# A change to a kernel

A Trainium2 kernel in Tile. Each change is traced through the code before it is run; then its result is given, and at the end why.

## The inputs

The reference program's inputs, by name, type and shape:

~~~text
x: float32 [8, 256, 512]
ctx_2048: float32 [8, 256, 512]
L0_xattn_ssm_kernel: float32 [32, 512]
L0_xattn_D: float32 [32]
L0_ffn_w1: float32 [2048, 512]
L0_ffn_b1: float32 [2048]
L0_ffn_w2: float32 [512, 2048]
L0_ffn_b2: float32 [512]
L1_xattn_context_lens: int32 [1]
L1_xattn_Wq: float32 [512, 512]
L1_xattn_bq: float32 [512]
L1_xattn_gq: float32 [512]
L1_xattn_Wk: float32 [512, 512]
L1_xattn_bk: float32 [512]
L1_xattn_gk: float32 [512]
L1_xattn_Wv: float32 [512, 512]
L1_xattn_bv: float32 [512]
L1_xattn_Wk_img: float32 [512, 512]
L1_xattn_bk_img: float32 [512]
L1_xattn_gk_img: float32 [512]
L1_xattn_Wv_img: float32 [512, 512]
L1_xattn_bv_img: float32 [512]
L1_xattn_Wo: float32 [512, 512]
L1_xattn_bo: float32 [512]
L1_ffn_wa: float32 [512, 16]
L1_ffn_rg: float32 [16, 512, 256]
L1_ffn_rgb: float32 [16, 256]
L1_ffn_rw1: float32 [16, 512, 256]
L1_ffn_rb1: float32 [16, 256]
L1_ffn_rw2: float32 [16, 256, 512]
L1_ffn_rb2: float32 [16, 512]
L1_ffn_sg: float32 [2, 512, 256]
L1_ffn_sgb: float32 [2, 256]
L1_ffn_sw1: float32 [2, 512, 256]
L1_ffn_sb1: float32 [2, 256]
L1_ffn_sw2: float32 [2, 256, 512]
L1_ffn_sb2: float32 [2, 512]
~~~

## The kernel

This version passes the check below. Parts that the changes do not touch are left out, as marked.

~~~python
from contextlib import ExitStack, contextmanager
import concourse.bass as bass
import concourse.tile as tile
from concourse import mybir
from concourse.masks import make_identity
from concourse._compat import with_exitstack
F32 = mybir.dt.float32
BF16 = mybir.dt.bfloat16
AF = mybir.ActivationFunctionType
ALU = mybir.AluOpType
AX = mybir.AxisListType
PSUM = bass.MemoryType.PSUM
DRAM = bass.MemoryType.DRAM
P = 128
B, S, D = 8, 256, 512
DC = D // P
NT = B * S
H, HD = 32, 8
EXT = 12
PAIRS = 36
YSTEP = 64
FF = 2048
# ... lines 23 to 32 left out
LN_EPS = 1e-5
# ... lines 34 to 37 left out
def view(t, offset, dims):
    return bass.AP(tensor=t.tensor, offset=t.offset + offset, ap=[list(t.ap[0])] + dims)
# ... lines 40 to 42 left out
    first = len(block.bb.instructions)
# ... lines 44 to 58 left out
def tile_kernel(ctx: ExitStack, tc: tile.TileContext, a: dict, out: bass.AP):
    nc = tc.nc
    const = ctx.enter_context(tc.tile_pool(name="const", bufs=1))
    stat = ctx.enter_context(tc.tile_pool(name="stat", bufs=6))
# ... lines 63 to 73 left out
    ln_eps, ln_eps2 = column(LN_EPS, "ln_eps"), column(LN_EPS * LN_EPS, "ln_eps2")
# ... lines 75 to 82 left out
    xs = const.tile([P, 2, B, D], F32, name="xs")
    xv = a["x"].rearrange("(b h p) d -> p h b d", p=P, h=2)
    def load_rows(h):
        for b in range(B):
            nc.sync.dma_start(xs[:, h, b, :], xv[:, h, b, :])
# ... lines 88 to 116 left out
    def moments(tiles, name):
        mv = stat.tile([P, len(tiles), 2], F32, tag="mv", name=f"{name}_mv")
        for i, t in enumerate(tiles):
            moment(mv[:, i, :], t, f"{name}{i}")
        return mv
    def transposed(pool, src, name, tag, chunks=range(DC)):
        ps = pool.tile([P, DC, P], F32, tag=tag, name=name)
        for at, c in enumerate(chunks):
# ... lines 125 to 131 left out
    psA = tc.tile_pool(name="psA", bufs=2, space=PSUM)
    pp = psA.__enter__()
    class Ternary:
# ... lines 135 to 140 left out
        def load(self, i):
            raw = fp.tile([P, FF], F32, tag="big", bufs=4, name=f"{self.name}_raw{i}")
            k = self.wT.shape[0] // self.n
            nc.scalar.dma_start(
                raw.rearrange("p (j f) -> p j f", f=self.wT.shape[1]),
                self.wT[i * k : (i + 1) * k, :].rearrange("(j p) f -> p j f", p=P),
            )
            self.raws.append(raw)
# ... lines 149 to 157 left out
        def scales(self):
            name = self.name
            tot = pp.tile([P, 1], F32, tag="tr", name=f"{name}_tot")
# ... lines 161 to 202 left out
    def root(ve, name):
# ... lines 204 to 212 left out
    class Pair:
        def __init__(self, g):
            half, b0 = g // 4, 2 * (g % 4)
            self.nm, self.g = f"f{g}", g
            self.T = [xs[:, half, b0 + i, :] for i in range(2)]
        def moments(self):
            self.mv = moments(self.T, self.nm)
            self.factor()
        def factor(self):
            ve = stat.tile([P, 2], F32, tag="rs_ve", name=self.nm + "a_ve")
            affine(ve, self.mv[:, :, 1], 1.0 + LN_EPS, ln_eps2)
            self.r = root(ve, self.nm + "a")
        def rounded(self):
            nm, xc = self.nm, fp.tile([P, 2, D], F32, tag="xc", bufs=2, name=self.nm + "_xc")
            self.xc = xc
            for i in range(2):
                nc.vector.tensor_scalar(
                    xc[:, i, :], self.T[i], self.mv[:, i, 0:1], None, ALU.subtract
# ... lines 231 to 238 left out
        def gradually(self):
            nm = self.nm
            self.mv = stat.tile([P, 2, 2], F32, tag="mv", name=nm + "_mv")
            for i in range(2):
                moment(self.mv[:, i, :], self.T[i], f"{nm}{i}")
                yield
            nmean = stat.tile([P, 2], F32, tag="nmr", bufs=2, name=nm + "_nm")
            times(nmean, self.mv[:, :, 0], -1.0)
# ... lines 247 to 249 left out
            for i in range(2):
                nc.scalar.activation(
                    self.xc[:, i, :], self.T[i], AF.Identity, bias=nmean[:, i : i + 1]
# ... lines 253 to 286 left out
        def turn_x(self):
            nm = self.nm
            self.xq = []
            for i in range(2):
                ps = transposed(pp, self.xc[:, i, :], f"{nm}_xT{i}", "tr")
                xq = fp.tile([P, DC, P], BF16, tag="xq", bufs=2, name=f"{nm}_xq{i}")
                nc.scalar.activation(xq, ps, AF.Identity, bias=nmagic)
                self.xq.append(xq)
        def turn_u(self):
            nm = self.nm
            ps = pp.tile([P, 2, P], F32, tag="tr", name=nm + "_uT")
# ... lines 298 to 300 left out
            nc.scalar.copy(self.ub, ps)
            self.hs = []
            for i in range(2):
                k = (2 * self.g + i) % 6
                pool, bufs = (fp, 4) if k < 4 else (fm, 2)
                self.hs.append(pool.tile([P, FF], F32, tag="big", bufs=bufs, name=f"{nm}_h{i}"))
            self.hsum = stat.tile([P, 2, 2], F32, tag="hsum", name=nm + "_hsum")
        def hidden(self, i, half):
            hp = pp.tile([P, FF // 2], F32, tag="conv", name=f"{self.nm}_hp{i}{half}")
# ... lines 310 to 344 left out
        def scales(self):
            nm = self.nm
            ve = stat.tile([P, 2], F32, tag="rs_ve", name=nm + "h_ve")
            affine(ve, self.hss, 1.0 / FF, ln_eps)
            self.rh = root(ve, nm + "h")
        def rounded_back(self):
            nm = self.nm
            qh, ah, _ = quant_scales(self.hmax, self.rh, nm + "hq")
# ... lines 353 to 357 left out
                )
            self.hq = [None, None]
        def turn_back(self, i, f):
            if f == 0:
                self.hq[i] = fp.tile([P, FC, P], BF16, tag="hq", bufs=2, name=f"{self.nm}_hq{i}")
            ps = transposed(pp, self.hs[i][:, f * D : (f + 1) * D], f"{self.nm}_hT{i}{f}", "tr")
            nc.scalar.activation(
                self.hq[i][:, f * DC : (f + 1) * DC, :], ps, AF.Identity, bias=nmagic
            )
        def back(self, i):
            op = pp.tile([P, D], F32, tag="mm", bufs=2, name=f"{self.nm}_op{i}")
            for c in range(FC):
                nc.tensor.matmul(
                    op, lhsT=self.hq[i][:, c, :], rhs=w2q[:, c, :], start=(c == 0), stop=(c == FC - 1)
                )
            self.op = op
        def update(self, i):
            T = self.T[i]
            nc.vector.scalar_tensor_tensor(T, self.op, self.s2[:, i : i + 1], T, ALU.mult, ALU.add)
            nc.gpsimd.tensor_tensor(T, T, b2b, ALU.add)
    dpool = ctx.enter_context(tc.tile_pool(name="dram", bufs=1, space=DRAM))
    xd = dpool.tile([XROWS, D], F32, name="xd")
    yd = dpool.tile([XROWS + P, D], F32, name="yd")
    blank = const.tile([P, P], F32, name="blank")
    nc.gpsimd.memset(blank, 0.0)
    fill = lambda: nc.sync.dma_start(
        xd.rearrange("(p j) (c q) -> p (j c) q", p=P, q=P),
        blank.unsqueeze(1).to_broadcast([P, XROWS // P * DC, P]),
    )
    mix = tc.tile_pool(name="mix", bufs=2, side="right")
    mp = mix.__enter__()
    kp = fp.tile([H, 640], F32, tag="big", bufs=4, name="kp")
    nc.vector.memset(kp, 0.0)
    nc.scalar.dma_start(kp[:, P - 1 : P - 1 + D], a["ssm_kernel"])
    dcol = mp.tile([H, 1], F32, bufs=1, name="dcol")
    nc.scalar.dma_start(dcol, a["D"])
    G = 2
    A = DC * B
    kgs = fp.tile([P, 2, A, G * HD], F32, tag="xc", bufs=2, name="kgs")
    def load_group(g):
        kg = kgs[:, g % 2, :, :]
        queue = nc.sync if g else nc.scalar
        queue.dma_start(kg, a["ctxG"][g].rearrange("p (a n) -> p a n", n=G * HD))
        return kg
    kg0 = load_group(0)
    loads = in_order(tc, ("SP",))
    loads.__enter__()
    load_rows(0)
    nc.vector.tensor_tensor(kp[:, P - 1 : P], kp[:, P - 1 : P], dcol, ALU.add)
    kpd = dpool.tile([H, 640], F32, name="kpd")
    nc.scalar.dma_start(kpd, kp)
    nc.scalar.activation(stat.tile([P, 1], F32, tag="first", bufs=1, name="first"), zero, AF.Sqrt, bias=zero)
    qT = mp.tile([P, DC, NT], F32, bufs=1, name="qT")
    xns = fp.tile([P, 2, D], F32, tag="xc", bufs=2, name="xns")
    PERM = [0, 3, 1, 2]
    def turned(xn, nm, t0):
        ps = transposed(pp, xn, nm, "tr", PERM)
        return lambda copy: copy(qT[:, :, t0 : t0 + P], ps)
    def minus_mean(mv, r, n, name):
        nmr = stat.tile([P, n], F32, tag="nmr", bufs=2, name=name)
        nc.vector.scalar_tensor_tensor(nmr, mv[:, :, 0], -1.0, r, ALU.mult, ALU.mult)
        return nmr
    def first_norm():
        by_act, by_dve = (
            fp.tile([P, 4, D], F32, tag="big", bufs=4, name=f"xn0_{q}") for q in range(2)
        )
        mv = stat.tile([P, B, 2], F32, tag="mv0", bufs=1, name="ln0_mv")
        for b in range(B):
# ... lines 426 to 450 stand in the diff
            moment(mv[:, b, :], xs[:, 1, b, :], f"ln1_{b}")
            if b < B - 1:
                yield
        rest = rsqrt(mv[:, :, 1], ln_eps, B, "ln1")
        yield
        r = rest()
        nmr = minus_mean(mv, r, B, "ln1_nmr")
        for b in range(0, B + 2, 2):
            if b:
                for i in (b - 2, b - 1):
                    turned(xns[:, i % 2, :], f"q1_{i}", i * S + P)(nc.scalar.copy)
            if b < B:
                for i in (b, b + 1):
                    nc.scalar.activation(
                        xns[:, i % 2, :], xs[:, 1, i, :], AF.Identity,
                        bias=nmr[:, i : i + 1], scale=r[:, i : i + 1],
                    )
            yield
    def mixed(half):
        for b in range(B):
            t0 = b * S + half * P
            ps = pp.tile([P, D], F32, tag="tr", name=f"mix{b}_{half}")
            for c in range(DC):
                nc.tensor.transpose(
                    ps[:, c * P : (c + 1) * P], qT[:, PERM.index(c), t0 : t0 + P], ident
                )
            nc.vector.tensor_tensor(xs[:, half, b, :], xs[:, half, b, :], ps, ALU.add)
            yield
    qTv = qT.rearrange("p c (b n) -> p (c b) n", n=S)
    def wrap(dst, src, second=nc.scalar.copy):
        src = src.rearrange("p a (h i) -> p a h i", i=HD)
        nc.scalar.copy(dst[:, :, :, 0:HD], src)
        second(dst[:, :, :, HD:EXT], src[:, :, :, 0 : EXT - HD])
    late = []
    for n in range(2):
        t = mp.tile([P, A, 3, 11], F32, bufs=1, name=f"late{n}")
        nc.gpsimd.memset(t, 0.0)
        late.append(t)
    def pairs_of(g, kg):
        kx = mp.tile([P, DC * B, G, EXT], F32, tag="kx", name=f"kx{g}")
        wrap(kx, kg)
        kv = mp.tile([P, A * G, PAIRS], F32, tag="kv", name=f"kv{g}")
        nc.gpsimd.tensor_tensor(
            view(kv, 0, [[PAIRS, A * G], [HD, 4], [1, HD]]),
            view(kx, 0, [[EXT, A * G], [0, 4], [1, HD]]),
            view(kx, 0, [[EXT, A * G], [1, 4], [1, HD]]),
            ALU.mult,
        )
        nc.gpsimd.tensor_tensor(
            kv[:, :, 32:36],
            view(kx, 0, [[EXT, A * G], [1, 4]]),
            view(kx, 4, [[EXT, A * G], [1, 4]]),
            ALU.mult,
        )
        return kv
    def rows_of(g, second=nc.scalar.copy):
        qx = mp.tile([P, DC * B, G, EXT], F32, tag="qx", name=f"qx{g}")
        wrap(qx, qTv[:, :, g * G * HD : (g + 1) * G * HD], second)
        return qx
    def group(g):
        return pairs_of(g, load_group(g) if g > 1 else kg1), rows_of(g)
    def sums(h, wl, wh, c1):
        nc.vector.tensor_tensor(wh, wl[:, :, 0:2, :], wh, ALU.add)
        nc.vector.tensor_tensor(wl[:, :, 2, :], wl[:, :, 2, :], wh[:, :, 0, :], ALU.add)
        nc.vector.tensor_tensor(wh[:, :, 1, :], wl[:, :, 2, :], wh[:, :, 1, :], ALU.add)
    def finish(h, wl, wh, c1):
        nc.vector.tensor_tensor(
            qTv[:, :, h * HD : (h + 1) * HD], wh[:, :, 1, :], c1[:, :, 0:HD], ALU.add
        )
    tps = []
    def load_filter():
        h = len(tps)
        if h < H:
            tps.append(mp.tile([P, D], F32, tag="tp", bufs=3, name=f"tp{h}"))
            row = kpd[h : h + 1, :]
# ... lines 526 to 553 stand in the diff
                view(wc, l2 * A2 * 33 + 1, [[33, A2], [12, 3], [1, HD]]),
                view(y, HD, [[YSTEP, A2], [HD, 3], [1, HD]]),
                view(qx, q0, [[G * EXT, A2], [0, 3], [1, HD]]),
                ALU.mult,
            )
            for d, w in ((0, wl[:, at, 0:2, :]), (2, wh[:, at, :, :])):
                nc.vector.tensor_tensor(
                    w,
                    view(y, d * HD, [[YSTEP, A2], [HD, 2], [1, HD]]),
                    view(qx, q0 + d, [[G * EXT, A2], [1, 2], [1, HD]]),
                    ALU.mult,
                )
            nc.vector.tensor_tensor(
                view(wl, l2 * A2 * 24 + 16, [[24, A2], [4, 2], [1, 4]]),
                view(y, 32, [[YSTEP, A2], [0, 2], [1, 4]]),
                view(qx, q0 + 4, [[G * EXT, A2], [4, 2], [1, 4]]),
                ALU.mult,
            )
            if l2 == 0:
                between()
        if unfinished:
            finish(*unfinished)
        c1 = mp.tile([P, A, 11], F32, bufs=1, tag="c1", name=f"c1_{h}")
        nc.gpsimd.tensor_tensor(c1, wc[:, :, 0, :], wc[:, :, 1, :], ALU.add)
        nc.gpsimd.tensor_tensor(c1, c1, wc[:, :, 2, :], ALU.add)
        nc.gpsimd.tensor_tensor(c1[:, :, 0:3], c1[:, :, 0:3], c1[:, :, 8:11], ALU.add)
        return h, wl, wh, c1
# ... lines 581 to 593 stand in the diff
    norm1, mixed0, bias_rows = second_norm(), mixed(0), bias_parts()
    ahead = [p.gradually() for p in pairs[:2]]
    def between():
        if unfinished:
            sums(*unfinished)
        if 1 <= h <= 13:
            next(norm1)
        elif 17 <= h <= 24:
            next(mixed0)
        elif h > 24:
            next(ahead[0], None)
        for _ in range((0, 1, 3)[max(h - H + 3, 0)]):
            next(ahead[1])
    for g in range(H // G):
        kv, qx = following
        for hh in range(G):
# ... lines 610 to 616 stand in the diff
                (w1t if g == 3 else w2t).total()
        if g in (1, 2):
            w1t.sum(2 * g - 2)
            w1t.sum(2 * g - 1)
        elif g == 3:
            w1t.scales()
        elif g == 5:
            tc.keep_in_program_order(nc.scalar.preload_act_table_set("gelu_and_others"))
        elif g in (6, 7, 8, 9):
            w1t.round(len(w2t.raws))
            w2t.load(len(w2t.raws))
        elif g == 11:
            w2t.scales()
        elif 11 < g < 15:
            w2t.round(g - 12)
            if g == 14:
                w2t.round(3)
        if g in (8, 9):
            w2t.sum(g - 8)
        elif g == 10:
            w2t.sum(2)
            w2t.sum(3)
            nc.scalar.dma_start(b2b, a["w2b"].partition_broadcast(P))
        if g in (9, 10, 12):
            next(bias_rows, None)
    sums(*unfinished)
    finish(*unfinished)
    mixed1 = mixed(1)
    NTT = 2 * B
    wa = const.tile([P, DC, 32], F32, name="wa")
    nc.gpsimd.memset(wa, 0.0)
    nc.sync.dma_start(wa[:, :, 0:E], a["wa"].rearrange("(c p) e -> p c e", p=P))
    gb = const.tile([P, SH + E, EC], F32, name="gb")
    nc.sync.dma_start(gb, a["gb"])
    eb1 = const.tile([P, SH + E, EC], F32, name="eb1")
    nc.sync.dma_start(eb1, a["eb1"])
    sel = const.tile([P, E], F32, name="sel")
    nc.gpsimd.tensor_tensor(sel, ident[:, 0:E], ident[:, 32 : 32 + E], ALU.add)
    nc.gpsimd.tensor_tensor(sel, sel, ident[:, 64 : 64 + E], ALU.add)
    nc.gpsimd.tensor_tensor(sel, sel, ident[:, 96 : 96 + E], ALU.add)
    dmv = const.tile([P, NTT, 2], F32, name="dmv")
    dr = const.tile([P, NTT], F32, name="dr")
    class Root:
        def __init__(self, v, k, eps, name):
            self.name = name
            self.ve = stat.tile([P, 2], F32, tag="rs_ve", name=f"{name}_ve")
            affine(self.ve, v, k, eps)
        def log(self):
            s = stat.tile([P, 2], F32, tag="rs_s", name=f"{self.name}_s")
            self.r0 = stat.tile([P, 2], F32, tag="rs_r0", name=f"{self.name}_r0")
            nc.scalar.activation(s, self.ve, AF.Ln, bias=zero)
            nc.scalar.activation(self.r0, s, AF.Exp, bias=zero, scale=-0.5)
        def newton(self):
            return newton(self.ve, self.r0, 2, self.name)
    def squares(pool, nm, i, pre, ss):
        junk = pool.tile([P, D], F32, tag="junk", name=f"{nm}_junk{i}")
        nc.scalar.activation(
            junk, pre[:, i, :], AF.Square, bias=zero, accum_out=ss[:, i : i + 1]
        )
    def head_major(pool, psum, nm, pre, gain):
        dst = pool.tile([P, DC, S], F32, tag=nm[:2], name=nm + "_T")
        for i in range(2):
            ps = transposed(psum, pre[:, i, :], f"{nm}_tr{i}", "tr")
            half = dst[:, :, i * P : (i + 1) * P]
            if gain is None:
                nc.scalar.copy(half, ps)
            else:
                nc.vector.tensor_tensor(
                    half, ps, gain.unsqueeze(2).to_broadcast([P, DC, P]), ALU.mult
                )
        return dst
    gqk = const.tile([P, DC], F32, name="gqk")
    def project(psum, nm, lT, w, i):
        t = psum.tile([P, D], F32, tag="mm", name=f"{nm}_mm{i}")
        for c in range(DC):
            nc.tensor.matmul(
                t, lhsT=lT[:, c, i * P : (i + 1) * P], rhs=w[:, c, :],
                start=(c == 0), stop=(c == DC - 1),
            )
        return t
    class Batch:
# ... lines 698 to 703 stand in the diff
            r = root.newton()
            for i in range(2):
                nc.vector.tensor_scalar(pre[:, i, :], pre[:, i, :], r[:, i : i + 1], None, ALU.mult)
# ... lines 707 to 719 stand in the diff
                    self.xn.append(self.qpool.tile([P, D], F32, tag="xn", name=f"cxn{b}{i}"))
                    nc.vector.tensor_scalar(
                        self.xn[i], T[i], self.mv[:, i, 0:1], r[:, i : i + 1],
                        ALU.subtract, ALU.mult,
                    )
            if k in (2, 4):
                self.scaled(self.root, self.pre)
                self.done = self.pre
            if k in (0, 1):
# ... lines 729 to 737 stand in the diff
                if k == 2:
                    self.qpre, self.qss = self.columns("q")
                self.biased("q", self.xT, self.qpre, self.qss, k - 2)
            if k == 3:
                self.pre = self.qpre
            if k in (4, 5):
                if k == 4:
                    self.v = self.kpool.tile([P, 2, D], F32, tag="v", name=f"v{b}")
                nc.vector.tensor_tensor(
                    self.v[:, k - 4, :], project(self.psum, f"v{b}", self.cx, wsb["Wv"], k - 4), wsb["bv"], ALU.add
                )
        def biased(self, n, lT, pre, ss, i):
            nc.vector.tensor_tensor(
                pre[:, i, :], project(self.psum, f"{n}{self.b}", lT, wsb["W" + n], i), wsb["b" + n], ALU.add
            )
            self.to_square = (f"{n}{self.b}", i, pre, ss)
        def end(self, k):
            b = self.b
            self.turned(k)
            if k < 4:
                squares(self.kpool, *self.to_square)
            if k in (1, 3):
                ss = self.kss if k == 1 else self.qss
                self.root = Root(ss, 1.0 / D, rms_eps, f"{'kq'[k // 2]}{b}")
        def turned(self, k):
            b = self.b
            if k == 1:
                self.xT = self.qpool.tile([P, DC, S], F32, tag="xT", name=f"xT{b}")
                for i in range(2):
                    ps = transposed(self.psum, self.xn[i], f"xTp{b}{i}", "tr")
                    nc.scalar.copy(self.xT[:, :, i * P : (i + 1) * P], ps)
            if k == 3:
                self.kT = head_major(self.kpool, self.psum, f"kT{b}", self.done, None)
            if k == 5:
                self.qT = head_major(self.qpool, self.psum, f"qT{b}", self.done, gqk)
    def more_mixed():
        for _ in range(2):
            next(mixed1)
    one, two, three = pairs[:3]
    one.turn_x()
    one.turn_u()
    one.hidden(0, 0)
    for _ in ahead[1]:
        pass
    more_mixed()
    one.hidden(0, 1)
    more_mixed()
    one.hidden(1, 0)
    more_mixed()
    one.hidden(1, 1)
    more_mixed()
    mix.__exit__(None, None, None)
    aw = tc.tile_pool(name="aw", bufs=1, side="right")
    awp = aw.__enter__()
    wsb = {}
    for n in ("Wk", "Wv", "Wq", "Wo"):
        wsb[n] = awp.tile([P, DC, D], F32, name=f"{n}_sb")
        nc.sync.dma_start(wsb[n], a[n].rearrange("(c p) f -> p c f", p=P))
    for n in ("bk", "bv", "bq", "bo"):
        wsb[n] = awp.tile([P, D], F32, name=f"{n}_sb")
        nc.sync.dma_start(wsb[n], a[n].partition_broadcast(P))
    for n in ("gq", "gk"):
        wsb[n] = awp.tile([P, DC], F32, name=f"{n}_sb")
        nc.sync.dma_start(wsb[n], a[n])
    tc.keep_in_program_order(fill())
    tc.keep_in_program_order(
        nc.sync.dma_start(
            yd[NB * P + NO1 * Q :, :].rearrange("(p j) (c q) -> p (j c) q", p=P, q=P),
            blank.unsqueeze(1).to_broadcast([P, ((NO - NO1) * Q // P + 1) * DC, P]),
        )
    )
    first = tc.tile_pool(name="first", bufs=1, side="right")
    fk = first.__enter__()
    more = tc.tile_pool(name="more", bufs=2, side="right")
    fm = more.__enter__()
    two.turn_x()
    two.turn_u()
    one.centre()
    two.hidden(0, 0)
    three.moments()
    one.largest(0)
    two.hidden(0, 1)
    one.squares(0)
    three.rounded()
    two.hidden(1, 0)
    one.largest(1)
    one.squares(1)
    three.turn_x()
    one.scales()
    two.hidden(1, 1)
    three.turn_u()
    one.rounded_back()
    for g in range(2, 8 + 2):
        p = pairs[g] if g < 8 else None
        mid = pairs[g - 1] if g < 9 else None
        last = pairs[g - 2]
        left = pairs[g - 3] if g > 2 else None
        coming = pairs[g + 1] if g + 1 < 8 else None
        if g == 4:
            nc.vector.scalar_tensor_tensor(
                gqk, wsb["gq"], NHD**-0.5, wsb["gk"], ALU.mult, ALU.mult
# ... lines 839 to 844 stand in the diff
            )
        def turn_back(i, half):
# ... lines 847 to 854 stand in the diff
        if left:
            left.back(1)
        if mid:
            mid.centre()
            mid.largest(0)
        if left:
            left.update(1)
        if p and g > 2:
            p.turn_u()
        if mid:
            mid.squares(0)
        if p:
            p.hidden(0, 0)
        elif mid:
            mid.squares(1)
            more.__exit__(None, None, None)
            second = tc.tile_pool(name="second", bufs=1, side="right")
            batch.qpool = second.__enter__()
        turn_back(0, 0)
        if coming:
            coming.moments()
        if mid:
            mid.largest(1)
        prepare(0)
        if p:
            p.hidden(0, 1)
        turn_back(0, 1)
        if coming:
            coming.rounded()
        prepare(1)
        if p:
            p.hidden(1, 0)
        turn_back(1, 0)
        last.back(0)
        if mid and p:
            mid.squares(1)
        if mid:
            mid.scales()
        last.update(0)
        prepare(2)
        turn_back(1, 1)
        if p:
            p.hidden(1, 1)
        if mid:
            mid.rounded_back()
# ... lines 900 to 906 stand in the diff
    loads.__exit__(None, None, None)
    ffn.__exit__(None, None, None)
    psA.__exit__(None, None, None)
    with tc.tile_pool(name="att", bufs=2) as ap_, tc.tile_pool(
        name="psC", bufs=2, space=PSUM
    ) as pc:
        attention = in_order(tc)
        attention.__enter__()
        class Step:
            def __init__(self, batch, i, cp, p, oT):
                self.batch, self.b, self.i, self.cp, self.p, self.oT = batch, batch.b, i, cp, p, oT
                self.nm = f"{batch.b}{i}{cp}{p}"
            def scores(self, other):
                kT, qT = self.batch.kT, self.batch.qT
                self.sc, other.sc = (
                    pc.tile([P, 2, 2, S], F32, tag="sc", name=f"sc{s.nm}") for s in (self, other)
                )
                for cc in range(2):
                    for r in range(4):
                        rows = slice(r * NHD, (r + 1) * NHD)
                        c = 2 * self.cp + cc
                        nc.tensor.matmul(
                            (self, other)[r // 2].sc[:, r % 2, cc, :], lhsT=qT[rows, c, self.i * P : (self.i + 1) * P],
                            rhs=kT[rows, c, :], start=True, stop=True,
                        )
            def largest(self):
                self.mx = stat.tile([P, 4], F32, tag="mx", name=f"mx{self.nm}")
                nc.vector.tensor_reduce(
                    self.mx, self.sc.rearrange("p r c k -> p (r c) k"), AX.X, ALU.max, negate=True
                )
            def exps(self):
                self.pr = ap_.tile([P, 2, 2, S], F32, tag="pr", bufs=4, name=f"pr{self.nm}")
                self.den = stat.tile([P, 4], F32, tag="den", name=f"den{self.nm}")
                for h in range(4):
                    nc.scalar.activation(
                        self.pr[:, h // 2, h % 2, :], self.sc[:, h // 2, h % 2, :], AF.Exp,
                        bias=self.mx[:, h : h + 1], accum_out=self.den[:, h : h + 1],
                    )
            def normalise(self):
                rden = stat.tile([P, 4], F32, tag="rden", name=f"rden{self.nm}")
                nc.vector.reciprocal(rden, self.den)
                flat = self.pr.rearrange("p r c k -> p (r c) k")
                nc.gpsimd.tensor_tensor(
                    flat, flat, rden.unsqueeze(2).to_broadcast([P, 4, S]), ALU.mult
                )
            def turn(self):
                self.pts = []
                for rr in range(2):
                    pt = pc.tile([P, 2, 2, P], F32, tag="tr", name=f"pt{self.nm}{rr}")
                    for cc in range(2):
                        for k in range(2):
                            nc.tensor.transpose(
                                pt[:, cc, k, :], self.pr[:, rr, cc, k * P : (k + 1) * P], ident
                            )
                    pts = ap_.tile([P, 2, 2, P], F32, tag="pts", bufs=8, name=f"pts{self.nm}{rr}")
                    if rr:
                        nc.scalar.copy(pts, pt)
                    else:
                        nc.vector.tensor_copy(pts, pt)
                    self.pts.append(pts)
            def values(self, before):
                pts = before.pts + self.pts
                cp, v = self.cp, self.batch.v
                op = pc.tile([P, 2, P], F32, tag="mm", name=f"o{self.nm}")
                for cc in range(2):
                    for k in range(2):
                        for r in range(4):
                            d0 = (4 * (2 * cp + cc) + r) * NHD
                            nc.tensor.matmul(
                                op[r * NHD : (r + 1) * NHD, cc, :], lhsT=v[:, k, d0 : d0 + NHD],
                                rhs=pts[r][:, cc, k, :], start=(k == 0), stop=(k == 1),
                            )
                nc.scalar.copy(self.oT[:, 2 * cp : 2 * cp + 2, :], op)
        def project_out(b, i, oT):
            T = xs[:, i, b, :]
            fo = pc.tile([P, D], F32, tag="mm", name=f"fo{b}{i}")
            for c in range(DC):
                nc.tensor.matmul(
                    fo, lhsT=oT[:, c, :], rhs=wsb["Wo"][:, c, :], start=(c == 0), stop=(c == DC - 1)
                )
            nc.vector.tensor_tensor(T, T, fo, ALU.add)
            nc.gpsimd.tensor_tensor(T, T, wsb["bo"], ALU.add)
        class Norm:
            def __init__(self, b):
                self.at = slice(2 * b, 2 * b + 2)
                for i in range(2):
                    st = stat.tile([P, 6], F32, tag="bn", name=f"d{b}_bn{i}")
                    nc.vector.bn_stats(st, xs[:, i, b, :])
                    nc.vector.bn_aggr(dmv[:, 2 * b + i, :], st)
                self.root = Root(dmv[:, self.at, 1], 1.0, ln_eps, f"d{b}")
            def factor(self):
                nc.vector.tensor_copy(dr[:, self.at], self.root.newton())
        batches[1].kpool = batches[1].qpool = ap_
        batches[1].psum = pc
        steps = []
        for b in range(B):
            for i in range(2):
                oT = ap_.tile([P, DC, P], F32, tag="oT", name=f"oT_{b}{i}")
                steps += [(b, i, cp, p, oT) for cp in range(2) for p in range(2)]
        for n in range(len(steps) + 4):
            coming = None
# ... lines 1008 to 1014 stand in the diff
                if k < 6 and steps[n].b + 1 < B:
                    coming = batches[steps[n].b + 1]
            if 0 < n <= len(steps):
                steps[n - 1].normalise()
            if coming:
                coming.begin(k)
            if k == 7 and n > 8:
                finished.root.log()
            if n < len(steps) and n % 2:
                steps[n].exps()
            if n < len(steps) and n % 2 == 0:
                steps[n].scores(steps[n + 1])
                steps[n].largest()
            if 2 <= n < len(steps) + 2:
                steps[n - 2].turn()
            if n < len(steps) and n % 2 == 0:
                steps[n + 1].largest()
                steps[n].exps()
# ... lines 1033 to 1038 stand in the diff
                finished.factor()
            if 3 <= n < len(steps) + 3 and steps[n - 3].p:
                steps[n - 3].values(steps[n - 4])
            if n >= 4 and steps[n - 4].cp and steps[n - 4].p:
                project_out(steps[n - 4].b, steps[n - 4].i, steps[n - 4].oT)
        finished = Norm(B - 1)
        finished.root.log()
        finished.factor()
        attention.__exit__(None, None, None)
    second.__exit__(None, None, None)
    first.__exit__(None, None, None)
    aw.__exit__(None, None, None)
    mo = ctx.enter_context(tc.tile_pool(name="moe", bufs=1))
    experts = ctx.enter_context(tc.tile_pool(name="experts", bufs=3))
    pd = ctx.enter_context(tc.tile_pool(name="psD", bufs=4, space=PSUM))
    TB = 512
    def weights(names, e, name):
        src = [a[n][e] if isinstance(e, int) else a[n][bass.ds(e, 1)].rearrange("o d f -> (o d) f") for n in names]
        gu = experts.tile([P, DC, 2, EF], F32, tag="gu", bufs=5, name=f"{name}_gu")
        for k in range(2):
            nc.sync.dma_start(gu[:, :, k, :], src[k].rearrange("(c p) f -> p c f", p=P))
        w2 = experts.tile([P, EC, D], F32, tag="w2", bufs=4, name=f"{name}_w2")
        nc.sync.dma_start(w2, src[2].rearrange("(c p) f -> p c f", p=P))
        return gu, w2
    xTs = [
        experts.tile([P, DC, TB], F32, tag="gu", bufs=5, name=f"xT{tb}") for tb in range(2)
    ] + [mo.tile([P, DC, TB], F32, name=f"xT{tb}") for tb in (2, 3)]
    shared_names = ("sg", "sw1", "sw2")
    shw = [weights(shared_names, e, f"s{e}") for e in range(SH)]
    sb = experts.tile([P, SH, D], F32, tag="xr", bufs=2, name="sb")
    for e in range(SH):
        nc.sync.dma_start(sb[:, e, :], a["eb2"][E + e : E + e + 1].to_broadcast([P, D]))
    srow = mo.tile([P, D], F32, name="srow")
    base = mo.tile([P, E], F32, name="base")
    nc.gpsimd.iota(
        base, pattern=[[NS * P, E]], base=0, channel_multiplier=0,
        allow_small_or_imprecise_dtypes=True,
    )
    blockno = mo.tile([P, NO], F32, name="blockno")
    nc.gpsimd.iota(
        blockno, pattern=[[1, NO]], base=0, channel_multiplier=0,
        allow_small_or_imprecise_dtypes=True,
    )
    rev = mo.tile([P, E], F32, name="rev")
    for e in range(E):
        nc.gpsimd.memset(rev[:, e : e + 1], float(E - e))
    nc.gpsimd.tensor_tensor(srow, sb[:, 0, :], sb[:, 1, :], ALU.add)
    b1rows = dpool.tile([E, 2, EF], F32, name="b1rows")
    def bias_rows_out():
        for k, cols in enumerate((gb, eb1)):
            ps = pd.tile([E * EC, P], F32, tag="gh", name=f"b1T{k}")
            nc.tensor.transpose(ps, cols[:, SH:, :].rearrange("p e c -> p (e c)"), ident)
            rows = mo.tile([P, TB], F32, tag="ge", bufs=2, name=f"b1s{k}")[0 : E * EC, 0:P]
            nc.scalar.copy(rows, ps)
            nc.scalar.dma_start(b1rows[:, k, :].rearrange("e (c p) -> e c p", p=P), rows)
    stage = in_order(tc)
    stage.__enter__()
    tile_of = lambda t: xs[:, t % 2, t // 2, :]
    lg = pd.tile([P, NTT, E], F32, tag="po", name="lg")
    def normed(t, name):
        xn = mo.tile([P, D], F32, tag="xn", bufs=8, name=name)
        nc.vector.tensor_scalar(
            xn, tile_of(t), dmv[:, t, 0:1], dr[:, t : t + 1], ALU.subtract, ALU.mult
        )
        return xn
    def tiles_in(tb):
        for j in range(TB // P):
            t = tb * (TB // P) + j
            ps = transposed(pd, normed(t, f"dxn{t}"), f"dxT{t}", "gh")
            nc.scalar.copy(xTs[tb][:, :, j * P : (j + 1) * P], ps)
# ... lines 1109 to 1122 left out
    def gate_up(tb, e, f, w):
        gp = pd.tile([P, TB], F32, tag="gh", name=f"gp{e}_{tb}{f}")
# ... lines 1125 to 1129 left out
        up = pd.tile([P, TB], F32, tag="gh", name=f"up{e}_{tb}{f}")
# ... lines 1131 to 1136 left out
    def gated(tb, e, f, gu, yT):
        gp, up = gu
        ge = mo.tile([P, TB], F32, tag="ge", bufs=2, name=f"ge{e}_{tb}{f}")
# ... lines 1140 to 1161 left out
    slot = mo.tile([P, 2, NTT], mybir.dt.uint32, name="slot")
    over = mo.tile([P, 1], mybir.dt.int32, name="over")
    expert = mo.tile([P, NO], mybir.dt.int32, name="expert")
    def route():
# ... lines 1166 to 1172 left out
        for k in range(2):
# ... lines 1174 to 1183 left out
            hot.append(oh)
# ... lines 1185 to 1240 left out
        for t in range(NTT):
            xn = normed(t, f"dxs{t}")
            for k in range(2):
                ins = nc.gpsimd.indirect_dma_start(
                    out=xd, out_offset=offset(ap=slot[:, k, t : t + 1], axis=0),
                    in_=xn, in_offset=None,
# ... lines 1247 to 1249 left out
                scatters.append(ins)
# ... lines 1251 to 1264 left out
    class Unit:
# ... lines 1266 to 1275 left out
        def turn(self):
            self.xT = mo.tile([P, DC, NS * P], F32, tag="xTe", bufs=2, name=f"{self.name}_xT")
            for i in range(self.n // P):
                ps = transposed(pd, self.xr[:, i, :], f"{self.name}_xTp{i}", "gh")
                nc.scalar.copy(self.xT[:, :, i * P : (i + 1) * P], ps)
        def turn_back(self):
            pass
        def products(self):
            n = self.n
            self.y = mo.tile([P, EC, NS * P], F32, tag="y", bufs=2, name=f"{self.name}_y")
            for f in range(EC):
                gu = []
                for k in range(2):
# ... lines 1289 to 1294 left out
                    gu.append(ps)
# ... lines 1296 to 1313 left out
    class Double:
        def __init__(self, j):
# ... lines 1316 to 1321 left out
            for s in range(2):
                e = nc.sync.value_load(expert[0:1, 2 * j + s : 2 * j + s + 1], min_val=0, max_val=E - 1)
                self.w.append(weights(("rg", "rw1", "rw2"), e, f"{self.name}{s}"))
# ... lines 1325 to 1331 left out
        def turn(self):
            self.xT = mo.tile([P, DC, NS * P], F32, tag="xTe", bufs=2, name=f"{self.name}_xT")
            ps = transposed(pd, self.xr[:, 0, :], f"{self.name}_xTp", "gh")
            nc.scalar.copy(self.xT[:, :, 0:P], ps)
# ... lines 1336 to 1351 left out
        def turn_back(self):
# ... lines 1353 to 1355 left out
            nc.scalar.copy(self.y[:, :, 0:P], ps)
# ... lines 1357 to 1384 left out
    for (tb, e, f), n in zip(rest, (2, 2, 3, 3, 3, 3, 2)):
        gated(tb, e, f, gate_up(tb, e, f, shw[e]), yTs[tb])
        for _ in range(n):
# ... lines 1388 to 1394 left out
    for _ in pieces:
# ... lines 1396 to 1402 left out
    for i in range(len(order)):
        if i + 1 < len(order):
            units.append(order[i + 1]())
# ... lines 1406 to 1415 left out
    def gathered(t, rows, k):
        yg = mo.tile([P, D], F32, tag="xn", bufs=8, name=f"yg{t}{k}")
# ... lines 1418 to 1435 left out
    for tb in (2, 3):
        yT = hidden_rows(tb)
        for e in range(SH):
            for f in range(EC):
                gated(tb, e, f, gate_up(tb, e, f, shw[e]), yT)
                for _ in range(2 if tb + e + f > 2 else 0):
# ... lines 1442 to 1468 left out
def kernel(**inputs):
# ... lines 1470 to 1474 left out
    rev = ctx.T[::-1]
    ctx_g = rev.reshape(DC, P, B, H // 2, 16).transpose(3, 1, 0, 2, 4).reshape(H // 2, P, DC * B * 16)
    ctx_b = rev.reshape(DC, P, B, S).transpose(2, 1, 0, 3).reshape(B, P, DC * S)
    columns = lambda v: v.reshape(-1, P).T
    by_expert = lambda s, r: np.concatenate([s, r]).reshape(SH + E, EC, P).transpose(2, 0, 1)
    laid = {
# ... lines 1481 to 1485 left out
        "w1T": a["L0_ffn_w1"].T,
        "w1b": a["L0_ffn_b1"],
        "w2T": a["L0_ffn_w2"].T,
# ... lines 1489 to 1517 left out
    return r.results[0]["out"].reshape(B, S, D)
~~~

## The check

Each version is built for the chip and then run in the instruction-level simulator with its race detector on. The run must end, and the outputs must be finite and agree with the reference within bounds. A version can fail by a data race, a semaphore race, a deadlock, NaN or inf, wrong values, a read of memory that it has not written, or a refusal by the build. The simulator fills memory that was never written with NaN and refuses most reads of bytes that still belong to an earlier tile. Tile gives a tile its slot at its first write; tiles of one tag take their slots in the order in which the code first writes them, while other ready work may be reordered; a deadlock over slots is found when the kernel is built.

## Change 1, to the kernel above

~~~diff
--- before.py
+++ after.py
@@ -426,25 +426,20 @@
             moment(mv[:, b, :], xs[:, 0, b, :], f"ln0_{b}")
         r = rsqrt(mv[:, :, 1], ln_eps, B, "ln0")()
         nmr = minus_mean(mv, r, B, "ln0_nmr")
-        copies = []
+        first_products()
         for i in range(4):
             nc.scalar.activation(
                 by_act[:, i, :], xs[:, 0, i, :], AF.Identity, bias=nmr[:, i : i + 1],
                 scale=r[:, i : i + 1],
             )
-            copies.append((turned(by_act[:, i, :], f"q0_{i}", i * S), nc.scalar.copy))
             j = 4 + i
             nc.vector.tensor_scalar(
                 by_dve[:, i, :], xs[:, 0, j, :], mv[:, j, 0:1], r[:, j : j + 1],
                 ALU.subtract, ALU.mult,
             )
-            copies.append((turned(by_dve[:, i, :], f"q0_{j}", j * S), nc.vector.tensor_copy))
-            if i:
-                for _ in range(2):
-                    to_place, copy = copies.pop(0)
-                    to_place(copy)
-        for to_place, copy in copies:
-            to_place(copy)
+        for i in range(4):
+            turned(by_act[:, i, :], f"q0_{i}", i * S)(nc.scalar.copy)
+            turned(by_dve[:, i, :], f"q0_{4 + i}", (4 + i) * S)(nc.vector.tensor_copy)
     def second_norm():
         mv = stat.tile([P, B, 2], F32, tag="mv1", bufs=1, name="ln1_mv")
         for b in range(B):
@@ -526,28 +521,30 @@
             nc.sync.dma_start(
                 tps[h], bass.AP(tensor=row.tensor, offset=row.offset, ap=[[1, P], [1, D]])
             )
-    def head(h, kv, qx, between):
+    def product(h, kv, l2):
+        y = pp.tile([P, 2, B, YSTEP], F32, tag="conv", name=f"y{h}_{l2}")
+        for ll in range(2):
+            lc = PERM[2 * l2 + ll]
+            for mc in range(lc + 1):
+                dl = (lc - mc) * P
+                m0 = (DC - 1 - mc) * B
+                nc.tensor.matmul(
+                    y[:, ll, :, 0:PAIRS],
+                    lhsT=tps[h][:, dl : dl + P],
+                    rhs=view(kv, (m0 * G + h % G) * PAIRS, [[G * PAIRS, B], [1, PAIRS]]),
+                    start=(mc == 0),
+                    stop=(mc == lc),
+                )
+        return y
+    def head(h, kv, qx, between, made=()):
         hh = h % G
-        tp = tps[h]
         load_filter()
         wl = fp.tile([P, A, 3, HD], F32, tag="hq", bufs=2, name=f"wl{h}")
         wh = pp.tile([P, A, 2, HD], F32, tag="mm", name=f"wh{h}")
         wc = late[h % 2]
         A2 = 2 * B
         for l2 in range(DC // 2):
-            y = pp.tile([P, 2, B, YSTEP], F32, tag="conv", name=f"y{h}_{l2}")
-            for ll in range(2):
-                lc = PERM[2 * l2 + ll]
-                for mc in range(lc + 1):
-                    dl = (lc - mc) * P
-                    m0 = (DC - 1 - mc) * B
-                    nc.tensor.matmul(
-                        y[:, ll, :, 0:PAIRS],
-                        lhsT=tp[:, dl : dl + P],
-                        rhs=view(kv, (m0 * G + hh) * PAIRS, [[G * PAIRS, B], [1, PAIRS]]),
-                        start=(mc == 0),
-                        stop=(mc == lc),
-                    )
+            y = made[l2] if made else product(h, kv, l2)
             at = slice(l2 * A2, (l2 + 1) * A2)
             q0 = l2 * A2 * G * EXT + hh * EXT
             nc.vector.tensor_tensor(
@@ -581,13 +578,17 @@
     mixing = in_order(tc)
     mixing.__enter__()
     kv0 = pairs_of(0, kg0)
-    kg1 = load_group(1)
     load_filter()
     load_filter()
+    kg1 = load_group(1)
     load_rows(1)
     b1c = stat.tile([P, FC], F32, tag="b1c", bufs=1, name="b1c")
     nc.sync.dma_start(b1c, a["w1b"].rearrange("(p c) -> p c", p=P))
+    made = []
+    def first_products():
+        made.append(product(0, kv0, 0))
     first_norm()
+    made.append(product(0, kv0, 1))
     following = kv0, rows_of(0, nc.vector.tensor_copy)
     unfinished = None
     pairs = [Pair(g) for g in range(8)]
@@ -610,7 +611,7 @@
             h = g * G + hh
             if hh == 0 and g + 1 < H // G:
                 following = group(g + 1)
-            unfinished = head(h, kv, qx, between)
+            unfinished = head(h, kv, qx, between, () if h else made)
             if h < 4:
                 w1t.load(h)
             if hh == 0 and g in (3, 11):
@@ -698,6 +699,8 @@
         def __init__(self, b, pools, psum):
             self.b, self.psum = b, psum
             self.kpool, self.qpool = pools
+        def load(self):
+            b = self.b
             self.cx = (self.kpool or fk).tile([P, DC, S], F32, tag="cx", name=f"cx{b}")
             nc.sync.dma_start(self.cx, a["ctxB"][b].rearrange("p (c n) -> p c n", n=S))
         def scaled(self, root, pre):
@@ -707,13 +710,17 @@
         def columns(self, n):
             pre = (self.kpool if n == "k" else self.qpool).tile([P, 2, D], F32, tag="pre", name=f"{n}{self.b}_pre")
             return pre, stat.tile([P, 2], F32, tag="ss", name=f"{n}{self.b}_ss")
+        def moments(self):
+            b = self.b
+            self.mv = moments([xs[:, i, b, :] for i in range(2)], f"c{b}")
+            self.root = Root(self.mv[:, :, 1], 1.0, ln_eps, f"c{b}")
         def begin(self, k):
-            if k in (1, 2, 4):
+            if k in (0, 2, 4):
                 self.root.log()
         def middle(self, k):
             b = self.b
             T = [xs[:, i, b, :] for i in range(2)]
-            if k == 1:
+            if k == 0:
                 r = self.root.newton()
                 self.xn = []
                 for i in range(2):
@@ -729,9 +736,6 @@
                 if k == 0:
                     self.kpre, self.kss = self.columns("k")
                 self.biased("k", self.cx, self.kpre, self.kss, k)
-            if k == 0:
-                self.mv = moments(T, f"c{b}")
-                self.root = Root(self.mv[:, :, 1], 1.0, ln_eps, f"c{b}")
             if k == 1:
                 self.pre = self.kpre
             if k in (2, 3):
@@ -839,6 +843,8 @@
             )
         if g == 7:
             batch = Batch(0, (fk, None), pp)
+            batch.load()
+            following = Batch(1, (None, None), None)
         if g == 8:
             tc.keep_in_program_order(
                 nc.scalar.preload_act_table_set("natural_log_exp_and_others")
@@ -847,8 +853,12 @@
             for f in (2 * half, 2 * half + 1):
                 last.turn_back(i, f)
         def prepare(k):
+            if g == 9 and k == 2:
+                following.moments()
             if g == 8 or g == 9 and k < 2:
                 k += 4 * (g - 8)
+                if k == 0:
+                    batch.moments()
                 batch.begin(k)
                 batch.middle(k)
                 batch.end(k)
@@ -900,7 +910,8 @@
         prepare(3)
         if coming:
             coming.turn_x()
-    batches = [batch, Batch(1, (None, None), None)]
+    batches = [batch, following]
+    following.load()
     pairs[7].back(1)
     pairs[7].update(1)
     mixing.__exit__(None, None, None)
@@ -1008,7 +1019,7 @@
             k = n % 8
             if n < len(steps):
                 if k == 0 and 0 < steps[n][0] < B - 1:
-                    batches.append(Batch(steps[n][0] + 1, (ap_, ap_), pc))
+                    batches[-1].load()
                 if n % 2 == 0:
                     for j in (n, n + 1):
                         steps[j] = Step(batches[steps[j][0]], *steps[j][1:])
@@ -1033,6 +1044,9 @@
             if coming:
                 coming.middle(k)
                 coming.end(k)
+            if k == 7 and n + 9 < len(steps):
+                batches.append(Batch((n + 9) // 8, (ap_, ap_), pc))
+                batches[-1].moments()
             if k == 6 and n > 8:
                 finished = Norm((n - 14) // 8)
             elif k == 7 and n > 8:
~~~

### Trace

1. The hunks in order.
- `first_norm`: the product call is put in, and all transposes move behind all scalings. Touches PSUM tag "tr", `by_act`, `by_dve`, `qT`.
- `product` is split out of `head`; `head` takes `made`. Touches PSUM tag "conv", `tps`, `kv`.
- Setup: `load_group(1)` moves behind two `load_filter()` calls; `made` is filled around `first_norm()`. Touches the SP queue, `kgs`, "tp".
- Group loop: head 0 gets `made`.
- `Batch`: `load` and `moments` become methods; `log` moves from k=1 to k=0, and the newton and `xn` writes do too. Touches tags "cx", "mv", "rs_ve", "xn".
- g == 7: `batch.load()` is called and `following` becomes Batch 1. In `prepare`, moments calls are added.
- After the FFN loop: `batches = [batch, following]`, then `following.load()`.
- Attention: `batches[-1].load()` at k == 0, and a new Batch with moments at k == 7.

2. Products and names. `first_norm` calls `first_products`, a name bound in `tile_kernel` before `first_norm()` runs, so the closure resolves. `product(0, kv0, 0)` reads `tps[0]` and `kv0`; both exist, since `pairs_of(0, kg0)` and two `load_filter()` calls come first. For l2=0 the rows are PERM[0]=0 and PERM[1]=3, for l2=1 they are 1 and 2, as in the old loop, and `h % G` equals `hh`. Each `y` is 2·8·64·4 = 4096 bytes, two banks, with one bank per `ll`, so each `start` clears only its own bank. The Trainium skill's PSUM page gives the 2 KiB bank as the region that the first matmul clears. Two "conv" slots hold `y0_0` and `y0_1`; head 1 allocates only after head 0 has read them. No third conv tile is asked for in between. This closes.

3. SP order. Do the earlier filter loads block the queue for ever? They wait on `kpd`, written by an ACT-queue DMA from `kp`, after the Vector add of `dcol`. None of these needs `kg1` or `load_rows(1)`. `tps[2]` takes the third "tp" slot in head 0, and `tps[3]` takes slot 0 after product 0. No cycle arises there.

4. The transposes in `first_norm`. Each `turned(...)(copy)` writes one "tr" tile and copies it at once, alternating ACT and Vector. All eight scalings precede them on those engines, so no copy is in front of its own source. `by_act` and `by_dve` each hold all four blocks, so nothing is overwritten.

5. Batch indices. There are 64 steps. At n=7, (7+9)//8 = 2, so Batch 2 is appended; `load` at n=8 (b=1) reaches it as `batches[-1]`. At n=47 Batch 7 is made and is loaded at n=48. At n=55, 64 < 64 is false. `coming` at n=0 is `batches[1]`, whose moments were taken at g=9 and whose pools are set before the loop. `cx1` goes into `fk`, one slot, after `cx0` was last read at k=5. The x rows of batch 1 come from pairs 0 and 4, and the last `update(1)` of pair 4 is at g=7. These indices agree.

6. Log and root order. `root` from `moments` is logged at begin(0) and used at middle(0). The K root is set at end(1) and logged at begin(2); the Q root is set at end(3) and logged at begin(4). The sequence holds.

7. The `xn` move for batch 0. At g=8 `second = tc.tile_pool(name="second", bufs=1, side="right")` gives `batch.qpool`, ahead of `prepare(0)`. `self.qpool.tile([P, D], F32, tag="xn", name=f"cxn{b}{i}")` asks for two tiles of one tag with no `bufs` of its own: one slot for two tiles. So the write of `xn[1]` on Vector must wait until the last reader of `xn[0]` is done. That reader is the PE transpose in `turned(1)`, at end(1). Before the change the write was at middle(1), with only the projection matmuls and the `xn[0]` transposes still to pass on PE. Now it is at middle(0), one stage earlier. Question: does anything between depend on what stands behind `xn[1]` on Vector?

8. The g=8 program by engine, under `mixing = in_order(tc)`, which is exited only after the FFN loop.
- Vector: moments, newton, write `xn[0]`, write `xn[1]`, then `biased("k", ..., 0)` writing `kpre[:, 0]`.
- ACT: copies of `turn_back(0, 0)` (f=0,1), the log, then at end(0) `squares`, which reads `kpre[:, 0]`, then copies of `turn_back(0, 1)` (f=2,3).
- PE: transposes f=0,1, projection of K block 0, transposes f=2,3, projection of K block 1, transposes of `xn[0]`.

9. Slots on PE. Tag "tr" in `psA` has two buffers. Tiles f=0 and f=1 are freed by ACT copies ahead of `squares`. Tiles f=2 and f=3 then fill both slots, and their ACT copies come after `squares`. The "mm" slots are no obstacle: the tile of `left.back(1)` is released by `left.update(1)`, earlier on Vector, so both K projections can be placed. The transpose of `xn[0]` needs a third "tr" tile, hence the ACT copy of f=2.

10. Closing the chain. The `xn[0]` transpose waits for the f=2 copy. That copy stands behind `squares` of block 0 on ACT. `squares` waits for `kpre[:, 0]`. That write stands behind the `xn[1]` write on Vector. The `xn[1]` write waits for the `xn[0]` transpose. This is a cycle. In the old order, `squares` of block 0 had no `xn` write in front of its source, and at k=1 the `xT` copies preceded `squares` on ACT, so it did not exist. Can any link be relaxed? Vector and ACT queues are strict FIFO by the Trainium skill's PSUM page, so only a build-time reordering could part them. The body of `in_order` is left out; its plain use without an engine list, beside `in_order(tc, ("SP",))`, indicates that the compute engines are covered.

11. Later batches. Batches 1 to 7 take `xn` from `ap_`, opened with `bufs=2`, so both tiles fit and the early write is harmless. "mv" and "rs_ve" have six buffers, and few tiles stand between the moments of a batch and their use. The added NaN or race routes are not seen: `xn` and `mv` are written before every read.

12. Weighing. The only fault found is the slot cycle of batch 0 at g=8, met when the build places slots. It depends on program order being kept on Vector, ACT and PE, which the open `mixing` block indicates. Forecast: the build finds a deadlock on the single "xn" slot of pool "second".

Verdict before the run: it deadlocks (chance of passing: 12 in 100).

### Result

The version deadlocked.

~~~text
DeadlockException: Deadlock detected!
Tile cx1_3772 (needed by I-3773, InstDMACopy from kernel.py::705) is waiting for a slot of tag 'cx' of pool 'first' (bufs=1); all of that tag's slots are held by cx0_3229.
Tile cxn01_3480 (needed by I-3481, InstTensorScalarPtr from kernel.py::728) is waiting for a slot of tag 'xn' of pool 'second' (bufs=1); all of that tag's slots are held by cxn00_3478.
Tile xTp00_3511 (needed by I-3512, InstMatmult from kernel.py::125) is waiting for a slot of tag 'tr' of pool 'psA' (bufs=2); all of that tag's slots are held by f6_hT02_3492, f6_hT03_3498.
If the tiles on a line above must be live at the same time, raise bufs= for their tag or give some of them another tag.
  line 1529, in kernel: with tile.TileContext(nc) as tc:
~~~

## Trying a fix

Step 10 found it: cxn01_3480 waits for the single "xn" slot held by cxn00_3478, whose transpose into xTp00_3511 waits for f6_hT02_3492 or f6_hT03_3498. cx1_3772 waits only downstream. Writing `xn[1]` at stage 1 breaks the cycle without the space of a second slot.

~~~diff
--- before.py
+++ after.py
@@ -722,10 +722,11 @@
             T = [xs[:, i, b, :] for i in range(2)]
             if k == 0:
-                r = self.root.newton()
+                self.r = self.root.newton()
                 self.xn = []
-                for i in range(2):
+            if k < 2:
+                for i in (k,):
                     self.xn.append(self.qpool.tile([P, D], F32, tag="xn", name=f"cxn{b}{i}"))
                     nc.vector.tensor_scalar(
-                        self.xn[i], T[i], self.mv[:, i, 0:1], r[:, i : i + 1],
+                        self.xn[i], T[i], self.mv[:, i, 0:1], self.r[:, i : i + 1],
                         ALU.subtract, ALU.mult,
                     )
~~~

`kpre[:, 0]` now has only the `xn[0]` write ahead of it, so `squares` of block 0 runs, the f=2 copy frees a "tr" slot, and the `xn[0]` transposes release "xn" for the stage-1 write. SBUF use stays the same. `self.r` lives one stage longer, with likely enough "stat" slots. A hidden fault in attention, where the new moments and loads were not reached, is the main remaining risk. Chance of passing: 82 in 100.

The patched version passed the check.

The run confirms that the cycle is gone and that the longer life of `self.r` does no harm in the check. The body of `newton`, which places that tile, is left out, so the forecast had to guess at its pool and slots. The patched version was not run on a chip. The patch cures the fault. It gives up the early write of `xn[1]` in every batch, though batches 1 to 7 have two "xn" slots in `ap_`; a branch on the batch could keep it there.

## Why change 1 failed

The deciding rule, that a tile waits while all slots of its tag are held, is stated by the message; that a slot is held until its tile's last read is not in its words, but the passing run agrees with it. Before the change, `end(0)` and `turn_back(0, 1)` came ahead of both `xn` writes, so one slot sufficed.

On a chip. The build stops while the instructions are being ordered, so no program exists and nothing reaches a chip.

The trace in hindsight. The forecast of a deadlock was right. Steps 7 to 10 decided it, and they hold. Step 5 already has `cx1` wait for the last read of `cx0`; the message lists that wait, but it is only downstream. Steps 8 to 10 rested on `in_order`, whose body is left out; the result supports their reading that ACT and Vector keep program order. Step 11 finds the early write harmless for later batches; the patched version keeps the early write of `xn[0]` alone.

To carry over. When a tile's write is moved earlier, count the slots of its tag in each pool it may come from. Where engines keep program order, follow it on each of them from the write that must wait for a slot to the last reader of the tile that holds the slot, PSUM slots included.
